# A change to a kernel

A Trainium2 kernel in raw Bass. Each change is traced through the code before it is run; then its result is given, and at the end why.

## The inputs

From the reference program:

~~~python
kernel_name = 'mk_hybrid_d2_jaxref_r8_579c6a'
~~~

The reference program's inputs, by name, type and shape:

~~~text
L0_attn_a_u: float32 [4, 1024, 128]
L0_attn_a_A_log: float32 [16]
L0_attn_a_x_proj_w: float32 [96, 128]
L0_attn_a_dt_proj_w: float32 [128, 64]
L0_attn_a_dt_proj_b: float32 [128]
L0_attn_a_D: float32 [128]
L0_attn_b_g1: float32 [128]
L0_attn_b_Wq: float32 [1024, 128]
L0_attn_b_Wkv: float32 [128, 128]
L0_attn_b_Wout: float32 [128, 1024]
L0_attn_b_g2: float32 [128]
L0_ffn_kernel: float32 [128, 128]
L0_ffn_bias: float32 [128]
L0_ffn_a: float32 [128, 16]
L0_ffn_b: float32 [16, 128]
L1_attn_a_Qw: float32 [128, 128]
L1_attn_a_Kw: float32 [128, 128]
L1_attn_a_Vw: float32 [128, 128]
L1_attn_b_Wqkv: float32 [384, 128]
L1_attn_b_bqkv: float32 [384]
L1_attn_b_Wo: float32 [128, 128]
L1_attn_b_bo: float32 [128]
L1_attn_b_wq: float32 [8]
L1_attn_b_wk: float32 [8]
L1_ffn_ln1_weight: float32 [128]
L1_ffn_ln1_bias: float32 [128]
L1_ffn_ln2_weight: float32 [128]
L1_ffn_ln2_bias: float32 [128]
L1_ffn_qkv_weight: float32 [256, 128]
L1_ffn_proj_weight: float32 [128, 128]
L1_ffn_router_weight: float32 [128, 8]
L1_ffn_moe_w1: float32 [8, 128, 512]
L1_ffn_moe_w2: float32 [8, 512, 128]
~~~

## The kernel

This version passes the check below. Parts that the changes do not touch are left out, as marked.

~~~python
from contextlib import ExitStack
import numpy as np
import concourse.bass as bass
from concourse import mybir
F32 = mybir.dt.float32
BF16 = mybir.dt.bfloat16
F16 = mybir.dt.float16
I32 = mybir.dt.int32
U32 = mybir.dt.uint32
ALU = mybir.AluOpType
ACT = mybir.ActivationFunctionType
AX = mybir.AxisListType
RMAX = bass.bass_isa.ReduceOp.max
P = 128
D = 128
BATCH, SEQ = 4, 1024
TOKENS = BATCH * SEQ
TILES = TOKENS // P
BTILES = SEQ // P
GT = 4
GROUPS = TILES // GT
EPS = 1e-5
class Chain:
    def __init__(self, eng, sem, base=0):
        self.eng, self.sem, self.base, self.n = eng, sem, base, 0
    def __call__(self, ins):
        ins.then_inc(self.sem, 1)
        self.n += 1
        self.eng.wait_ge(self.sem, self.base + self.n)
def steps(eng, n, unroll, peel, body):
    rounds = (n - peel) // unroll
    with eng.Fori(0, rounds) as i:
        for u in range(unroll):
            body(i * unroll + u, u, False)
    for g in range(rounds * unroll, n):
        body(g, g % unroll, g == n - 1)
def follows(g, ahead, count=GROUPS):
    return not isinstance(g, int) or g + ahead < count
def newton_rsqrt(eng, step, y, v, t):
    step(eng.tensor_scalar(y.bitcast(I32), v.bitcast(I32), -0.5, 1597463007.0, ALU.mult, ALU.add))
    for _ in range(3):
        step(eng.scalar_tensor_tensor(out=t, in0=y, scalar=-0.5, in1=y, op0=ALU.mult, op1=ALU.mult))
        step(eng.tensor_tensor(t, t, v, ALU.mult))
        step(eng.scalar_tensor_tensor(out=y, in0=t, scalar=1.5, in1=y, op0=ALU.add, op1=ALU.mult))
class Core:
    def __init__(self, nc, ctx):
        self.nc, self.ctx, self.sems = nc, ctx, []
        self.X = self.sb("X", [P, TILES, D])
        self.ident = self.sb("ident", [P, P])
        self.identb = self.sb("identb", [P, P], BF16)
        self.rstd = self.sb("rstd", [P, TILES])
        self.shift = self.sb("shift", [P, TILES])
        self.rstd2 = self.sb("rstd2", [P, TILES])
        self.shift2 = self.sb("shift2", [P, TILES])
        self.stats = self.sb("stats", [P, TILES, 6])
# ... lines 56 to 60 left out
    def sem(self, name):
        self.sems.append(self.nc.alloc_semaphore(name=name))
        return self.sems[-1]
# ... lines 64 to 67 left out
def load_stream(core, x):
    nc = core.nc
    loaded, made = core.sem("x_loaded"), core.sem("ident_made")
    with nc.Block() as block:
        @block.sync
        def _(sp):
            sp.dma_start(core.X[:], x.rearrange("(t p) d -> p t d", p=P)).then_inc(loaded, 16)
            sp.wait_ge(loaded, 16)
        @block.gpsimd
        def _(pool):
            pool.memset(core.ident[:], 0.0).then_inc(made, 1)
            pool.wait_ge(made, 1)
            pool.affine_select(out=core.ident[:], in_=core.ident[:], compare_op=ALU.not_equal, fill=1.0, base=0,
                               pattern=[[-1, P]], channel_multiplier=1).then_inc(made, 1)
            pool.wait_ge(made, 2)
            pool.tensor_copy(core.identb[:], core.ident[:]).then_inc(made, 1)
def store_stream(core, out):
    stored = core.sem("out_stored")
    with core.nc.Block() as block:
        @block.sync
        def _(sp):
            sp.dma_start(out.rearrange("(t p) d -> p t d", p=P), core.X[:]).then_inc(stored, 16)
            sp.wait_ge(stored, 16)
def moments(dve, step, stats, n, mean, var, t, eps):
    me, m2e, mo, m2o = (stats[:, :, k] for k in (1, 2, 4, 5))
# ... lines 93 to 95 left out
    step(dve.scalar_tensor_tensor(out=t, in0=t, scalar=n / 4.0, in1=t, op0=ALU.mult, op1=ALU.mult))
# ... lines 97 to 99 left out
def second_norm(dve, step, core, var, t):
    r2 = core.rstd2[:]
    step(dve.tensor_scalar(var, var, EPS, None, ALU.subtract))
    step(dve.tensor_tensor(var, var, core.rstd[:], ALU.mult))
    step(dve.tensor_tensor(var, var, core.rstd[:], ALU.mult))
# ... lines 105 to 120 stand in the diff
            newton_rsqrt(dve, step, core.rstd[:], var, t)
            if twice:
                step(dve.scalar_tensor_tensor(out=core.shift[:], in0=mean, scalar=-1.0, in1=core.rstd[:],
                                              op0=ALU.mult, op1=ALU.mult))
                second_norm(dve, step, core, var, t)
            scale = core.rstd2 if twice else core.rstd
            out = core.shift2 if twice else core.shift
            step(dve.scalar_tensor_tensor(out=out[:], in0=mean, scalar=-1.0, in1=scale[:], op0=ALU.mult, op1=ALU.mult))
def normalise(dve, core, out, g, last_inc=None):
    for j in range(GT):
        k = bass.ds(g * GT + j, 1)
        ins = dve.tensor_scalar(out[:, j, :], core.X[:, k, :], core.rstd[:, k], core.shift[:, k], ALU.mult, ALU.add)
    return ins
def ffn(core, name, w, bias, a_t, b):
    nc = core.nc
    with ExitStack() as ctx:
        sb = lambda n, s, dt=F32: core.sb(f"{name}_{n}", s, dt, ctx)
        ps = lambda n, s: core.ps(f"{name}_{n}", s, F32, ctx)
        sem = lambda n: core.sem(f"{name}_{n}")
        W, aT, B = sb("W", [D, D]), sb("aT", [16, D]), sb("B", [16, D])
        bias4, ones = sb("bias4", [1, GT, D]), sb("ones", [1, P])
        amax, top, scale, inv = sb("amax", [P, 1]), sb("top", [P, 1]), sb("scale", [P, 1]), sb("inv", [P, 1])
# ... lines 143 to 147 left out
        loaded, chain, absmax, allmax, ones_made, ab_made, weff_made = map(
            sem, ("loaded", "chain", "absmax", "allmax", "ones_made", "ab_made", "weff_made"))
        normed, turned, copied, product, added = map(sem, ("normed", "turned", "copied", "product", "added"))
        flat = core.X[:].rearrange("p t d -> p (t d)")
        with nc.Block() as block:
            @block.sync
            def _(sp):
                sp.dma_start(W[:], w).then_inc(loaded, 16)
                sp.dma_start(aT[:], a_t).then_inc(loaded, 16)
                sp.dma_start(B[:], b).then_inc(loaded, 16)
                for j in range(GT):
                    sp.dma_start(bias4[:, j, :], bias.rearrange("(o n) -> o n", o=1)).then_inc(loaded, 16)
            @block.gpsimd
            def _(pool):
                pool.memset(ones[:], 1.0).then_inc(ones_made, 1)
                pool.wait_ge(absmax, 1)
                pool.partition_all_reduce(top[:], amax[:], P, RMAX).then_inc(allmax, 1)
            @block.vector
            def _(dve):
                dve.sem_inc(added, 2)
                step = Chain(dve, chain)
                dve.wait_ge(loaded, 16 * 7)
                dve.tensor_reduce(amax[:], W[:], AX.X, ALU.max, apply_absolute_value=True).then_inc(absmax, 1)
                dve.wait_ge(allmax, 1)
                step(dve.reciprocal(inv[:], top[:]))
                step(dve.tensor_scalar(scale[:], top[:], 1.0 / 7.0, None, ALU.mult))
                step(dve.reciprocal(inv[:], scale[:]))
                step(dve.tensor_scalar(q[:], W[:], inv[:, 0:1], 12582912.0, ALU.mult, ALU.add))
                step(dve.tensor_scalar(q[:], q[:], 12582912.0, -8.0, ALU.subtract, ALU.max))
                step(dve.tensor_scalar(q[:], q[:], 7.0, scale[:, 0:1], ALU.min, ALU.mult))
# ... lines 178 to 184 left out
                def body(g, u, last):
                    if follows(g, 2):
                        norm(g + 2, u)
# ... lines 188 to 193 stand in the diff
                pe.sem_inc(turned, 2)
                pe.sem_inc(product, 2)
                pe.wait_ge(loaded, 16 * 7)
# ... lines 197 to 206 left out
                def body(g, u, last):
# ... lines 208 to 210 left out
                    pe.wait_ge(added, g + 1)
# ... lines 212 to 216 left out
                steps(pe, GROUPS, 2, 2, body)
            @block.scalar
            def _(act):
                act.sem_inc(copied, 2)
                def body(g, u, last):
                    act.wait_ge(turned, g + 3)
                    act.wait_ge(product, g + 1)
                    act.activation(uT[:, u, :], pT[:, u, :], ACT.Copy).then_inc(copied, 1)
                steps(act, GROUPS, 2, 0, body)
def scan_block(core, name, wbc, wdt, dtw, dtb, a_log, dvec):
    nc = core.nc
    NS = 16
    with ExitStack() as ctx:
        sb = lambda n, s, dt=F32: core.sb(f"{name}_{n}", s, dt, ctx)
        ps = lambda n, s: core.ps(f"{name}_{n}", s, F32, ctx)
        sem = lambda n: core.sem(f"{name}_{n}")
        Wbc, Wdt, Wz = sb("Wbc", [D, 96]), sb("Wdt", [D, 64]), sb("Wz", [64, D])
        zbias, dcol, A = sb("zbias", [P, 1]), sb("dcol", [P, 1]), sb("A", [P, NS])
# ... lines 235 to 238 left out
        delta, du, yT = (sb(n, [P, SEQ]) for n in ("delta", "du", "yT"))
        hi, mid, rest, rest2 = sb("hi", [96, SEQ], BF16), sb("mid", [96, SEQ], BF16), sb("rest", [96, SEQ]), sb("rest2", [96, SEQ])
        bc3 = sb("bc3", [P, SEQ], BF16)
        dA, Bs, dBu, state, yc = (sb(n, [P, 2, SEQ]) for n in ("dA", "Bs", "dBu", "state", "yc"))
# ... lines 243 to 246 left out
        s = dict(zip(names, map(sem, names)))
        flat = core.X[:].rearrange("p t d -> p (t d)")
        H = SEQ // 2
        with nc.Block() as block:
            @block.sync
            def _(sp):
                sp.dma_start(Wbc[:], wbc).then_inc(s["loaded"], 16)
                sp.dma_start(Wdt[:], wdt).then_inc(s["loaded"], 16)
                sp.dma_start(Wz[:], dtw).then_inc(s["loaded"], 16)
                sp.dma_start(zbias[:], dtb.rearrange("(d o) -> d o", o=1)).then_inc(s["loaded"], 16)
                sp.dma_start(dcol[:], dvec.rearrange("(d o) -> d o", o=1)).then_inc(s["loaded"], 16)
                sp.dma_start(A[:], a_log.rearrange("(o n) -> o n", o=1).to_broadcast([P, NS])).then_inc(s["loaded"], 16)
            @block.gpsimd
            def _(pool):
                pool.memset(sel[:], 0.0).then_inc(s["sel_made"], 1)
                for k in range(3):
                    pool.wait_ge(s["sel_made"], k + 1)
                    pool.affine_select(out=sel[0:96], in_=sel[0:96], compare_op=ALU.not_equal, fill=1.0, base=-32 * k,
                                       pattern=[[-1, 2 * NS], [0, P]], channel_multiplier=1).then_inc(s["sel_made"], 1)
                pool.sem_inc(s["multiplied"], 2)
                with pool.Fori(0, BATCH) as b:
                    def body(n, u, last):
                        it = b * NS + n
                        pool.wait_ge(s["du_made"], b + 1)
                        pool.wait_ge(s["b_copied"], it + 2)
                        pool.wait_ge(s["scanned"], it + 1)
                        pool.tensor_tensor(dBu[:, u % 2, :], Bs[:, u % 2, :], du[:], ALU.mult).then_inc(s["multiplied"], 1)
                    steps(pool, NS, 4, 0, body)
            @block.vector
            def _(dve):
                dve.sem_inc(s["scanned"], 2)
                dve.sem_inc(s["weighted"], 1)
                dve.sem_inc(s["added"], 1)
# ... lines 280 to 282 left out
                with dve.Fori(0, BATCH) as b:
# ... lines 284 to 300 left out
                    dve.tensor_tensor(delta[:], zpos[:], zexp[:], ALU.add).then_inc(s["delta_made"], 1)
                    dve.wait_ge(s["delta_made"], b + 1)
                    dve.tensor_tensor(du[:], delta[:], uT[:], ALU.mult).then_inc(s["du_made"], 1)
                    def body(n, u, last):
                        it = b * NS + n
                        dve.wait_ge(s["da_made"], it + 1)
                        dve.wait_ge(s["multiplied"], it + 3)
                        dve.tensor_tensor_scan(state[:, u % 2, :], dA[:, u % 2, :], dBu[:, u % 2, :], 0.0, ALU.mult,
                                               ALU.add).then_inc(s["scanned"], 1)
                        dve.wait_ge(s["scanned"], it + 3)
                        dve.wait_ge(s["c_made"], it + 1)
                        dve.wait_ge(s["summed"], it + 1)
                        dve.tensor_tensor(yc[:, u % 2, :], state[:, u % 2, :], pC[:], ALU.mult).then_inc(s["weighted"], 1)
                    steps(dve, NS, 4, 0, body)
# ... lines 315 to 320 stand in the diff
                act.activation(A[:], A[:], ACT.Exp).then_inc(s["a_made"], 1)
                act.wait_ge(s["a_made"], 1)
                act.activation(A[:], A[:], ACT.Copy, scale=-1.0).then_inc(s["a_made"], 1)
                act.wait_ge(s["a_made"], 2)
                act.sem_inc(s["b_copied"], 1)
                with act.Fori(0, BATCH) as b:
                    step = Chain(act, s["act_chain"], b * 2)
# ... lines 328 to 337 left out
                    step(act.activation(zexp[:], zabs[:], ACT.Exp, scale=-1.0))
                    act.activation(zexp[:], zexp[:], ACT.Ln, bias=1.0).then_inc(s["log_made"], 1)
                    def copy_b(n, u):
                        act.wait_ge(s["b_made"], b * NS + n + 1)
                        act.wait_ge(s["multiplied"], b * NS + n + 1)
                        act.activation(Bs[:, u % 2, :], pB[:], ACT.Copy).then_inc(s["b_copied"], 1)
# ... lines 344 to 353 stand in the diff
            @block.tensor
            def _(pe):
                halves = (slice(0, H), slice(H, SEQ))
                pe.sem_inc(s["summed"], 2)
# ... lines 358 to 360 left out
                with pe.Fori(0, BATCH) as b:
                    pe.wait_ge(s["normed"], b + 1)
                    pe.wait_ge(s["added"], b + 1)
# ... lines 364 to 381 left out
                    def spread_b(n):
                        pe.wait_ge(s["b_copied"], b * NS + n + 1)
# ... lines 384 to 386 left out
                    def spread_c(n):
                        pe.wait_ge(s["weighted"], b * NS + n + 1)
# ... lines 389 to 394 left out
                    def body(n, u, last):
# ... lines 396 to 399 left out
                        pe.wait_ge(s["weighted"], b * NS + n + 2)
# ... lines 401 to 410 left out
def causal_mqa(core, name, g1, wq_t, wkv_t, wout_t, g2):
    nc = core.nc
    NH, DH = 16, 64
    NQ = BTILES
    HALVES = NQ * (NQ + 1)
    HB = NH // 2
    RING, LAG = 4, 3
# ... lines 418 to 421 left out
    with ExitStack() as ctx:
        sb = lambda n, s, dt=F32: core.sb(f"{name}_{n}", s, dt, ctx)
        ps = lambda n, s: core.ps(f"{name}_{n}", s, F32, ctx)
        sem = lambda n: core.sem(f"{name}_{n}")
        Wq, Wkv, Wout = sb("Wq", [D, NH * DH]), sb("Wkv", [D, 2 * DH]), sb("Wout", [P, 8, D])
        gcol, g2row = sb("gcol", [P, 1]), sb("g2row", [P, D])
# ... lines 428 to 430 left out
        kv, V = sb("kv", [P, BTILES, 2 * DH]), sb("V", [P, BTILES, DH])
# ... lines 432 to 443 left out
        OUT = sb("OUT", [P, TILES, D])
# ... lines 445 to 449 left out
        s = dict(zip(names, map(sem, names)))
# ... lines 451 to 483 left out
        flat = {last: [u for sl in plans[last][0] for u in sl] + plans[last][1] for last in plans}
# ... lines 485 to 491 left out
        def wait_taken(eng, b, uses, n):
            q = taker(uses[n])
            count = sum(taker(u) == q for u in uses[:n + 1])
            eng.wait_ge(s[q], count if b is None else at_first[q] + b * per_row[q] + count)
# ... lines 496 to 515 left out
        def add_up(eng, b, qt, h, done):
            part, total = pT[:, h % RING], sums[:, qt % 2, h % 2]
            if h - qt * (qt + 1) < 2:
                eng.tensor_tensor(total, part, zero[:].rearrange("p (a c) -> p a c", c=1).to_broadcast([P, 2, 512]), ALU.add).then_inc(s[done], 1)
# ... lines 520 to 522 left out
        with nc.Block() as block:
            @block.sync
            def _(sp):
                sp.dma_start(Wkv[:], wkv_t).then_inc(s["loaded"], 16)
                sp.dma_start(Wq[:], wq_t).then_inc(s["loaded"], 16)
                sp.dma_start(gcol[:], g1.rearrange("(d o) -> d o", o=1)).then_inc(s["loaded"], 16)
                sp.dma_start(Wout[:], wout_t.rearrange("(j p) n -> p j n", p=P)).then_inc(s["loaded"], 16)
                sp.dma_start(g2row[:], g2.rearrange("(o d) -> o d", o=1).to_broadcast([P, D])).then_inc(s["loaded"], 16)
# ... lines 531 to 564 left out
            def _(act):
# ... lines 566 to 580 left out
                def take(b, last, qt):
                    act.wait_ge(s["pv_done"], b * HALVES + (qt + 1) * (qt + 2) + RING)
                    if qt > 0:
                        wait_taken(act, b, flat[last], flat[last].index(("B", qt - 1, 0, 1)))
# ... lines 585 to 608 left out
            def _(dve):
# ... lines 610 to 622 left out
                def side(uses, b, base, n, step):
# ... lines 624 to 629 left out
                    elif kind == "KV":
                        dve.tensor_copy(kv[:, 4 * c:4 * c + 4, :].rearrange("p t c -> p (t c)"), pX[:, n % 2]).then_inc(s["px_dve"], 1)
# ... lines 632 to 658 left out
                def scale(qt, row, part, step):
# ... lines 660 to 676 left out
                for n, (kind, qt, ahead, c) in enumerate(first_uses):
                    side(first_uses, None, 0, n, step)
                    if kind == "Q" and c == 1:
                        wait_taken(dve, None, first_uses, n)
                        for part in range(3):
                            scale(qt, 0, part, step)
                BEFORE = step.n
                def row(b, last):
                    step = Chain(dve, s["chain"], BEFORE + b * CH)
                    dve.tensor_copy(V[:], kv[:, :, DH:2 * DH]).then_inc(s["v_copied"], 1)
# ... lines 687 to 690 left out
                    for qt in range(NQ):
                        for k in range(2 * (qt + 1)):
                            if k % 2 == 1:
                                sum_even(b, qt, h - 1)
                            for key in slots[h]:
                                side(flat[last], b, base, n, step)
                                n += 1
                            for tile, ahead, part in when.get(h, []):
                                if part == 0:
                                    wait_taken(dve, b, flat[last], flat[last].index(("Q", tile, ahead, 1)))
                                scale(tile, b + ahead, part, step)
                            h += 1
# ... lines 703 to 708 stand in the diff
                    add_up(dve, b, qt, h, "summed_even")
                rows(dve, row)
            @block.tensor
            def _(pe):
# ... lines 713 to 716 left out
                def side(uses, b, base, n):
                    kind, qt, ahead, c = uses[n]
                    row = 0 if b is None else b + ahead
# ... lines 720 to 729 left out
                    elif kind == "Q":
                        wait_taken(pe, b, uses, uses.index(("U", 0, ahead, qt // 4))) if b is None or ahead else None
# ... lines 732 to 769 left out
                def row(b, last):
# ... lines 771 to 799 left out
                    for qt in range(NQ):
                        key = ("T", qt, 0, 1)
                        if qt >= EARLY:
                            wait_taken(pe, b, flat[last], flat[last].index(key))
                        for kt in range(qt + 1):
                            for half in range(2):
# ... lines 806 to 809 left out
                                for key in slots[h]:
                                    side(flat[last], b, base, n)
# ... lines 812 to 814 left out
                        values(*args)
                    if not last:
                        turn_keys(b + 1)
                    for key in tail:
# ... lines 819 to 839 stand in the diff
    SCALE = float(D) ** -0.5
    with ExitStack() as ctx:
        sb = lambda n, s, dt=F32: core.sb(f"{name}_{n}", s, dt, ctx)
        ps = lambda n, s: core.ps(f"{name}_{n}", s, F32, ctx)
        sem = lambda n: core.sem(f"{name}_{n}")
# ... lines 845 to 850 left out
        names = ("loaded hide_made normed turned u_copied q_made q_copied k_made k_copied v_made v_copied "
                 "s_made maxed scaled exped t_made t_copied o_made inverted added").split()
        s = dict(zip(names, map(sem, names)))
        with nc.Block() as block:
            @block.sync
            def _(sp):
                for t, a in ((Wq, qw), (Wk, kw), (Wv, vw)):
                    sp.dma_start(t[:], a).then_inc(s["loaded"], 16)
            @block.gpsimd
            def _(pool):
                pool.memset(hide[:], 0.0).then_inc(s["hide_made"], 1)
                pool.wait_ge(s["hide_made"], 1)
                pool.affine_select(out=hide[:], in_=hide[:], compare_op=ALU.is_ge, fill=-1e30, base=0,
                                   pattern=[[-1, P]], channel_multiplier=1).then_inc(s["hide_made"], 1)
            @block.vector
            def _(dve):
                dve.sem_inc(s["t_copied"], 1)
                dve.sem_inc(s["added"], 2)
                with dve.Fori(0, BATCH) as b:
                    for k in range(BTILES):
                        t = bass.ds(b * BTILES + k, 1)
                        ins = dve.tensor_scalar(nrm[:, bass.ts(k, D)], core.X[:, t, :].rearrange("p t d -> p (t d)"),
                                                core.rstd[:, t], core.shift[:, t], ALU.mult, ALU.add)
# ... lines 874 to 876 left out
                    def biggest(qt):
                        it = b * NQ + qt
                        dve.wait_ge(s["s_made"], it + 1)
                        dve.tensor_reduce(top[:, qt:qt + 1], pS[:, qt % 2, 0:P * (qt + 1)], AX.X, ALU.max)\
# ... lines 881 to 885 left out
                    for qt in range(NQ):
# ... lines 887 to 892 left out
                        dve.wait_ge(s["exped"], it + 3)
                        dve.reciprocal(inv[:, qt:qt + 1], rowsum[:, qt:qt + 1]).then_inc(s["inverted"], 1)
                        dve.wait_ge(s["inverted"], it + 1)
                        dve.wait_ge(s["o_made"], it + 2)
# ... lines 897 to 902 stand in the diff
                with act.Fori(0, BATCH) as b:
                    act.wait_ge(s["turned"], b + 1)
                    act.activation(uT[:], pS[:, 0, :], ACT.Copy).then_inc(s["u_copied"], 1)
                    act.wait_ge(s["q_made"], b + 1)
# ... lines 907 to 909 left out
                    for qt in range(NQ):
# ... lines 911 to 914 left out
                        act.activation(probs[:, qt % 2, 0:w], pS[:, qt % 2, 0:w], ACT.Exp, bias=ntop[:, qt:qt + 1],
                                       scale=SCALE, accum_out=rowsum[:, qt:qt + 1]).then_inc(s["exped"], 1)
            @block.tensor
            def _(pe):
# ... lines 919 to 922 left out
                with pe.Fori(0, BATCH) as b:
# ... lines 924 to 953 left out
                    for qt in range(NQ):
# ... lines 955 to 965 left out
                        pe.wait_ge(s["added"], it + 1)
# ... lines 967 to 978 left out
        self.core = core
# ... lines 980 to 986 left out
def clear_rows(core, ex):
    NZ = 20
    with ExitStack() as ctx:
        zeros = core.sb("zeros", [P, NZ * D], F32, ctx)
        made, stored = core.sem("zeros_made"), core.sem("zeros_stored")
        with core.nc.Block() as block:
            @block.vector
            def _(dve):
                dve.memset(zeros[:], 0.0).then_inc(made, 1)
            @block.sync
            def _(sp):
                sp.wait_ge(made, 1)
                n = ex.ROWS // (P * NZ)
                for k in range(n):
                    sp.dma_start(ex.rows_in[k * P * NZ:(k + 1) * P * NZ, :].rearrange("(p t) d -> p (t d)", p=P), zeros[:])\
                      .then_inc(stored, 16)
                sp.wait_ge(stored, 16 * n)
def experts(core, name, ex):
    nc = core.nc
    NE, CAP, HD, NKV, QW = ex.NE, ex.CAP, ex.HD, ex.NKV, ex.QW
    sem = lambda n: core.sem(f"{name}_{n}")
    with ExitStack() as top:
        HA = core.sb(f"{name}_HA", [P, TILES, D], F32, top)
        gate = core.sb(f"{name}_gate", [P, 2, TILES], F32, top)
# ... lines 1011 to 1017 stand in the diff
            router(core, name, ex, HA, X2, logits)
            routing(core, name, ex, logits, gate, slot_in, slot_out)
            scattered = sem("scattered")
            with nc.Block() as block:
                @block.gpsimd
                def _(pool):
                    for t in range(TILES):
                        for c in range(2):
                            pool.indirect_dma_start(
                                out=ex.rows_in, out_offset=bass.IndirectOffsetOnAxis(ap=slot_in[:, c, t:t + 1], axis=0),
                                in_=X2[:, t, :], in_offset=None).then_inc(scattered, 16)
                    pool.wait_ge(scattered, 16 * 2 * TILES)
        expert_products(core, name, ex)
        with ExitStack() as ctx:
            G = core.sb(f"{name}_G", [P, 2, TILES, D], F32, ctx)
            gathered, chain = [sem(f"gathered{c}") for c in range(4)], sem("join_chain")
            with nc.Block() as block:
                @block.gpsimd
                def _(pool):
                    for t in range(TILES):
                        for c in range(2):
                            pool.indirect_dma_start(
                                out=G[:, c, t, :], out_offset=None, in_=ex.rows_out,
                                in_offset=bass.IndirectOffsetOnAxis(ap=slot_out[:, c, t:t + 1], axis=0))\
                                .then_inc(gathered[t // 8], 16)
                    for q in gathered:
                        pool.wait_ge(q, 16 * 16)
                @block.vector
                def _(dve):
                    step = Chain(dve, chain)
                    step(dve.tensor_tensor(core.X[:], core.X[:], HA[:], ALU.add))
                    for q in range(4):
                        dve.wait_ge(gathered[q], 16 * 16)
                        for c in range(2):
                            for t in range(8 * q, 8 * q + 8):
                                ins = dve.scalar_tensor_tensor(out=core.X[:, t, :], in0=G[:, c, t, :],
# ... lines 1054 to 1059 stand in the diff
    with ExitStack() as ctx:
        sb = lambda n, s, dt=F32: core.sb(f"{name}_{n}", s, dt, ctx)
        ps = lambda n, s: core.ps(f"{name}_{n}", s, F32, ctx)
        sem = lambda n: core.sem(f"{name}_{n}")
# ... lines 1064 to 1066 left out
        QKV = sb("QKV", [P, TILES, QW])
        ATT = sb("ATT", [P, TILES, D])
        loaded, widened, bias_made, bias_kept, folded = map(sem, ("loaded", "widened", "bias_made", "bias_kept", "folded"))
        with ExitStack() as sub:
# ... lines 1071 to 1074 left out
            normed, turned, copied, product, kept = map(sem, ("q_normed", "q_turned", "q_copied", "q_product", "q_kept"))
            with nc.Block() as block:
                @block.sync
                def _(sp):
                    sp.dma_start(W[:], ex.qkv_t).then_inc(loaded, 16)
                    sp.dma_start(Wp[:], ex.proj_t).then_inc(loaded, 16)
                    sp.dma_start(wcol[:], ex.ln1_weight.rearrange("(d o) -> d o", o=1)).then_inc(loaded, 16)
                    sp.dma_start(bcol[:], ex.ln1_bias.rearrange("(d o) -> d o", o=1)).then_inc(loaded, 16)
                @block.vector
                def _(dve):
                    dve.sem_inc(kept, 2)
                    dve.wait_ge(loaded, 64)
                    dve.tensor_copy(bwide[:], bcol[:].to_broadcast([D, P])).then_inc(widened, 1)
# ... lines 1088 to 1100 left out
                    def body(g, u, last):
                        if follows(g, 2):
                            norm(g + 2, u)
                        dve.wait_ge(product, g + 3)
                        ts = bass.ds(g * GT, GT)
                        dve.tensor_tensor(QKV[:, ts, :], pY[:, u, :].rearrange("p (t c) -> p t c", c=QW),
                                          bias[:].rearrange("p (o c) -> p o c", o=1).to_broadcast([P, GT, QW]), ALU.add)\
                           .then_inc(kept, 1)
                    steps(dve, GROUPS, 2, 2, body)
                @block.tensor
                def _(pe):
# ... lines 1112 to 1123 left out
                    def body(g, u, last):
                        if not last:
                            turn(g + 1, 1 - u)
                        pe.wait_ge(copied, g + 3)
                        pe.wait_ge(kept, g + 1)
                        for j in range(GT):
                            ins = pe.matmul(pY[:, u, bass.ts(j, QW)], uT[:, u, bass.ts(j, P)], W[:], start=True, stop=True)
                        ins.then_inc(product, 1)
                    steps(pe, GROUPS, 2, 2, body)
                @block.scalar
                def _(act):
                    act.sem_inc(copied, 2)
                    def body(g, u, last):
                        act.wait_ge(turned, g + 3)
                        act.wait_ge(product, g + 1)
                        act.activation(uT[:, u, :], pT[:, u, :], ACT.Copy).then_inc(copied, 1)
                    steps(act, GROUPS, 2, 0, body)
        with ExitStack() as sub:
# ... lines 1142 to 1149 left out
            chain, multiplied, shifted, raised, weighted, spread = map(
                sem, ("a_chain", "a_multiplied", "a_shifted", "a_raised", "a_weighted", "a_spread"))
            with nc.Block() as block:
                @block.gpsimd
                def _(pool):
# ... lines 1155 to 1164 left out
                    def weigh(j, u):
                        J = bass.ds(j, 1)
                        pool.wait_ge(weighted, j + 1)
# ... lines 1168 to 1185 left out
                def _(dve):
                    dve.memset(sc[:], -1e30).then_inc(chain, 1)
                    dve.wait_ge(chain, 1)
# ... lines 1189 to 1199 left out
                    def weights(j, u, step):
# ... lines 1201 to 1203 left out
                        dve.tensor_tensor(v4(ew[:, u]), v4(ew[:, u]), wide(den[:, u]), ALU.mult).then_inc(weighted, 1)
# ... lines 1205 to 1228 left out
                def _(act):
                    with act.Fori(0, BTILES // 2) as i:
                        for u in range(2):
                            act.wait_ge(shifted, 2 * i + u + 1)
                            act.activation(ew[:, u], ew[:, u], ACT.Exp, scale=HD ** -0.5).then_inc(raised, 1)
        with ExitStack() as sub:
# ... lines 1235 to 1239 left out
            staged, turned, copied, product, kept, hidden = map(
                sem, ("p_staged", "p_turned", "p_copied", "p_product", "p_kept", "p_hidden"))
            with nc.Block() as block:
                @block.gpsimd
                def _(pool):
                    def body(g, u, last):
                        pool.wait_ge(turned, g + 1)
                        pool.tensor_copy(att[:, u], ATT[:, bass.ds(g * GT, GT), :]).then_inc(staged, 1)
                    steps(pool, GROUPS, 2, 0, body)
                @block.vector
                def _(dve):
                    dve.sem_inc(kept, 2)
                    def body(g, u, last):
                        dve.wait_ge(kept, g + 1)
                        normalise(dve, core, hid[:, u], g).then_inc(hidden, 1)
                        dve.wait_ge(hidden, g + 1)
# ... lines 1256 to 1261 stand in the diff
                    pe.sem_inc(turned, 2)
                    pe.sem_inc(product, 2)
                    def turn(g, u):
# ... lines 1265 to 1270 left out
                    def body(g, u, last):
                        if not last:
                            turn(g + 1, 1 - u)
                        pe.wait_ge(copied, g + 3)
                        pe.wait_ge(kept, g + 1)
                        for j in range(GT):
                            ins = pe.matmul(pY[:, u, bass.ts(j, P)], aT[:, u, bass.ts(j, P)], Wp[:], start=True, stop=True)
                        ins.then_inc(product, 1)
                    steps(pe, GROUPS, 2, 2, body)
                @block.scalar
                def _(act):
                    act.sem_inc(copied, 2)
                    def body(g, u, last):
                        act.wait_ge(turned, g + 3)
                        act.wait_ge(product, g + 1)
                        act.activation(aT[:, u, :], pT[:, u, :], ACT.Copy).then_inc(copied, 1)
                    steps(act, GROUPS, 2, 0, body)
def router(core, name, ex, HA, X2, logits):
    nc, NE = core.nc, ex.NE
    with ExitStack() as ctx:
        wrow, brow = (core.sb(f"{name}_{n}", [P, D], F32, ctx) for n in ("ln2w", "ln2b"))
        R = core.sb(f"{name}_R", [D, NE], F32, ctx)
# ... lines 1293 to 1296 left out
        loaded, turned, copied, product, chain, kept, made = map(
            lambda n: core.sem(f"{name}_{n}"), ("r_loaded", "r_turned", "r_copied", "r_product", "r_chain", "r_kept", "r_made"))
        wide = lambda t: t[:].rearrange("p (o d) -> p o d", o=1).to_broadcast([P, GT, D])
        with nc.Block() as block:
            @block.sync
            def _(sp):
                sp.dma_start(wrow[:], ex.ln2_weight.rearrange("(o d) -> o d", o=1).to_broadcast([P, D])).then_inc(loaded, 16)
                sp.dma_start(brow[:], ex.ln2_bias.rearrange("(o d) -> o d", o=1).to_broadcast([P, D])).then_inc(loaded, 16)
                sp.dma_start(R[:], ex.router_weight).then_inc(loaded, 16)
            @block.vector
            def _(dve):
                dve.sem_inc(kept, 2)
# ... lines 1309 to 1321 left out
                def body(g, u, last):
                    if follows(g, 2):
                        make(g + 2, u)
                    dve.wait_ge(product, g + 3)
                    dve.tensor_copy(logits[:, bass.ds(g * GT, GT), :],
                                    pL[:, u, 0:GT * NE].rearrange("p (t e) -> p t e", e=NE)).then_inc(kept, 1)
                steps(dve, GROUPS, 2, 2, body)
            @block.scalar
            def _(act):
                act.sem_inc(copied, 2)
                def body(g, u, last):
                    act.wait_ge(made, g + 1)
                    act.activation(X2[:, bass.ds(g * GT, GT), :], nrm[:, u], ACT.Copy)
                    act.wait_ge(turned, g + 3)
                    act.wait_ge(product, g + 1)
                    act.activation(xT[:, u, :], pT[:, u, :], ACT.Copy).then_inc(copied, 1)
                steps(act, GROUPS, 2, 0, body)
            @block.tensor
            def _(pe):
# ... lines 1341 to 1350 left out
                def body(g, u, last):
                    if not last:
                        turn(g + 1, 1 - u)
                    pe.wait_ge(copied, g + 3)
                    pe.wait_ge(kept, g + 1)
                    for j in range(GT):
                        ins = pe.matmul(pL[:, u, bass.ts(j, NE)], xT[:, u, bass.ts(j, P)], R[:], start=True, stop=True)
                    ins.then_inc(product, 1)
                steps(pe, GROUPS, 2, 2, body)
def routing(core, name, ex, logits, gate, slot_in, slot_out):
    nc, NE, CAP = core.nc, ex.NE, ex.CAP
    TE = TILES * NE
    with ExitStack() as ctx:
        sb = lambda n, s, dt=F32: core.sb(f"{name}_{n}", s, dt, ctx)
        before, ones = sb("before", [P, P]), sb("ones", [P, P])
# ... lines 1366 to 1374 left out
        consts, chain, shifted, raised, chosen, counted = map(
            lambda n: core.sem(f"{name}_{n}"), ("g_consts", "g_chain", "g_shifted", "g_raised", "g_chosen", "g_counted"))
        col = lambda t: t[:].rearrange("p (t o) -> p t o", o=1).to_broadcast([P, TILES, NE])
        erow = lambda t: t[:].rearrange("p (o e) -> p o e", o=1).to_broadcast([P, TILES, NE])
        with nc.Block() as block:
            @block.gpsimd
            def _(pool):
                pool.memset(ones[:], 1.0).then_inc(consts, 1)
                pool.memset(before[:], 1.0).then_inc(consts, 1)
                pool.wait_ge(consts, 2)
                pool.affine_select(out=before[:], in_=before[:], compare_op=ALU.is_gt, fill=0.0, base=0,
                                   pattern=[[1, P]], channel_multiplier=-1).then_inc(consts, 1)
                pool.iota(e8i[:], [[1, NE]], base=0, channel_multiplier=0).then_inc(consts, 1)
                pool.iota(tri[:], [[1, 2], [2 * P, TILES]], base=ex.ROWS, channel_multiplier=2).then_inc(consts, 1)
            @block.scalar
            def _(act):
                act.wait_ge(shifted, 1)
                act.activation(p[:], p[:], ACT.Exp).then_inc(raised, 1)
            @block.tensor
            def _(pe):
                pe.wait_ge(chosen, 1)
                pe.matmul(pB[:, 0:TE], before[:], sel[:].rearrange("p t e -> p (t e)"), start=True, stop=True)
                pe.matmul(pA[:, 0:TE], ones[:], sel[:].rearrange("p t e -> p (t e)"), start=True, stop=True)\
                  .then_inc(counted, 1)
# ... lines 1399 to 1543 left out
def full_attention(core, name, wqkv_t, bqkv, wo_t, bo, wq, wk):
    nc = core.nc
    NH, DH, SL, NP_ = 16, 8, 64, 8
    NQ = BTILES
# ... lines 1548 to 1551 left out
    with ExitStack() as ctx:
# ... lines 1553 to 1583 left out
        NT = len(torder)
# ... lines 1585 to 1587 left out
        with nc.Block() as block:
            @block.sync
            def _(sp):
                row = lambda a, n: a.rearrange("(o c) -> o c", o=1).to_broadcast([P, n])
                for t, a in ((W[:], wqkv_t), (Wo[:], wo_t), (bias[:], row(bqkv, C3)), (brow[:], row(bo, D)),
                             (wqr[:], row(wq, DH)), (wkr[:], row(wk, DH))):
                    sp.dma_start(t, a).then_inc(s["loaded"], 16)
            @block.gpsimd
            def _(pool):
                for t in (Q6, K6, KZ):
                    pool.memset(t[:], 0.0).then_inc(s["ones_made"], 1)
                pool.memset(V1[:], 1.0).then_inc(s["ones_made"], 1)
                pool.wait_ge(s["ones_made"], 4)
                pool.memset(k6v[:, :, 48:51], 1.0).then_inc(s["ones_made"], 1)
            @block.scalar
            def _(act):
# ... lines 1604 to 1606 left out
                with act.Fori(0, BATCH) as b:
                    act.wait_ge(s["turned"], b + 1)
                    act.activation(uT[:], p2[:, 0:2, :].rearrange("p a c -> p (a c)"), ACT.Copy).then_inc(s["u_copied"], 1)
                    for w, (v, slots) in enumerate(((q6v, QSLOT), (k6v, KSLOT))):
                        src = qkv[:, :, w * D:(w + 1) * D].rearrange("p t (h d) -> p t h d", d=DH)
# ... lines 1612 to 1628 left out
                    def take_queries(pr):
                        act.wait_ge(s["t_made"], b * NT + at[("QM", pr)] + 1)
                        act.activation(QM[:, pr % 2, :], pTb, ACT.Copy).then_inc(s["t_used"], 1)
                    take_queries(0)
                    for pr in range(NP_):
                        for j in range(2 * NQ):
# ... lines 1635 to 1637 left out
                            act.activation(PT[:, j % 4, :], p2[:, 2 * (j % 2):2 * (j % 2) + 2, :].rearrange("p a c -> p (a c)"),
                                           ACT.Exp).then_inc(s["exped"], 1)
# ... lines 1640 to 1642 left out
                        if pr > 0:
                            act.wait_ge(s["t_made"], b * NT + at[("O", pr - 1)] + 1)
                        act.activation(OT[:], pO[:], ACT.Copy).then_inc(s["o_used"], 1)
            @block.vector
            def _(dve):
                dve.sem_inc(s["s1_used"], 2)
                dve.sem_inc(s["t_used"], 1)
# ... lines 1650 to 1659 left out
                with dve.Fori(0, BATCH) as b:
# ... lines 1661 to 1678 left out
                    for w in range(2):
                        src = qkv[:, :, w * D:(w + 1) * D].rearrange("p t (h d) -> p t h d", d=DH)
# ... lines 1681 to 1686 left out
                    flat = qkv[:, :, D:2 * D]
# ... lines 1688 to 1690 left out
                    for w, v in enumerate((q6v, k6v)):
                        dve.wait_ge(s["h_cast"], b * 2 + w + 1)
                        src = qkv[:, :, w * D:(w + 1) * D].rearrange("p t (h d) -> p t h d", d=DH)
# ... lines 1694 to 1727 left out
                    def outputs(pr):
                        dve.wait_ge(s["t_made"], b * NT + at[("O", pr)] + 1)
# ... lines 1730 to 1733 left out
                        for half in range(2):
                            ins = dve.tensor_tensor(Z[:, 4 * half:4 * half + 4, 2 * pr:2 * pr + 2, :], v[:, half, :, :, 0:DH],
                                                    r[:, half].to_broadcast([P, 4, 2, DH]), ALU.mult)
                        ins.then_inc(s["t_used"], 1)
# ... lines 1738 to 1747 left out
                    for half in range(2):
                        dve.wait_ge(s["t_made"], b * NT + at[("Z", half)] + 1)
                        dve.tensor_copy(ZT[:, 4 * half:4 * half + 4, :].rearrange("p t q -> p (t q)"), pT[:])\
                           .then_inc(s["t_used"], 1)
                    xs = core.X[:, bass.ds(b * BTILES, BTILES), :]
                    step2 = s["z_made"]
                    dve.tensor_tensor(xs, xs, brow[:].rearrange("p (o d) -> p o d", o=1).to_broadcast([P, BTILES, D]),
                                      ALU.add).then_inc(step2, 1)
                    dve.wait_ge(step2, b + 1)
                    for half in range(2):
# ... lines 1758 to 1763 stand in the diff
                pe.sem_inc(s["pv_done"], 4)
                pe.wait_ge(s["loaded"], 16 * 6)
                pe.wait_ge(s["ones_made"], 5)
                q6f, k6f = Q6[:].rearrange("p t h c -> p t (h c)"), K6[:].rearrange("p t h c -> p t (h c)")
                pe.wait_ge(s["wqk_made"], 1)
                with pe.Fori(0, BATCH) as b:
# ... lines 1770 to 1784 left out
                    for pr in range(NP_):
                        for w, src in ((0, k6f), (1, q6f)):
# ... lines 1787 to 1800 left out
                    def turn(key):
                        kind, n = key
                        pe.wait_ge(s["t_used"], b * NT + at[key] + 1)
# ... lines 1804 to 1841 left out
                    for g in range(16 + AHEAD):
                        max_scores(g)
                        if g == 16:
                            turn(("QM", 0))
                            pe.wait_ge(s["t_used"], b * NT + at[("QM", 0)] + 2)
                    for pr in range(NP_):
# ... lines 1848 to 1860 left out
                        if pr < NP_ - 1:
                            pe.wait_ge(s["t_used"], b * NT + at[("QM", pr + 1)] + 2)
                    turn(("O", NP_ - 1))
                    pe.wait_ge(s["t_used"], b * NT + at[("O", NP_ - 1)] + 2)
                    turn(("Z", 0))
                    turn(("Z", 1))
                    pe.wait_ge(s["t_used"], b * NT + at[("Z", 1)] + 2)
# ... lines 1868 to 1909 left out
def program(nc, w, out, phases=tuple(range(8))):
    with ExitStack() as ctx:
        core = Core(nc, ctx)
        load_stream(core, w["x"].rearrange("b s d -> (b s) d"))
        ex = Experts(core, w)
# ... lines 1915 to 1921 stand in the diff
            elif n in (1, 3):
                ffn(core, f"ffn{n}", w["ffn_kernel"], w["ffn_bias"], w["ffn_a_t"], w["ffn_b"])
            elif n == 2:
                causal_mqa(core, "mqa", w["mqa_g1"], w["mqa_wq_t"], w["mqa_wkv_t"], w["mqa_wout_t"], w["mqa_g2"])
# ... lines 1926 to 1946 left out
~~~

## The check

Each version is built for the chip and then run in the instruction-level simulator with its race detector on. The run must end, and the outputs must be finite and agree with the reference within bounds. A version can fail by a data race, a semaphore race, a deadlock, NaN or inf, wrong values, a read of memory that it has not written, or a refusal by the build. The simulator fills memory that was never written with NaN and refuses most reads of bytes that still belong to an earlier tile.

## Change 1, to the kernel above

~~~diff
--- before.py
+++ after.py
@@ -105,16 +105,18 @@
     step(dve.tensor_scalar(var, var, EPS, None, ALU.add))
     newton_rsqrt(dve, step, r2, var, t)
     step(dve.tensor_tensor(r2, r2, core.rstd[:], ALU.mult))
+def row_moments(dve, core, src, first, n):
+    for k in range(n):
+        dve.bn_stats(core.stats[:, bass.ds(first + k, 1), :], src[:, bass.ds(first + k, 1), :])
 def stream_stats(core, name, src=None, twice=False):
-    src = core.X if src is None else src
     chain = core.sem(f"{name}_stats_chain")
     mean, var, t = (core.tmp[:, k, :] for k in range(3))
     with core.nc.Block() as block:
         @block.vector
         def _(dve):
-            with dve.Fori(0, TILES // GT) as i:
-                for u in range(GT):
-                    dve.bn_stats(core.stats[:, bass.ds(i * GT + u, 1), :], src[:, bass.ds(i * GT + u, 1), :])
+            if src is not None:
+                with dve.Fori(0, GROUPS) as g:
+                    row_moments(dve, core, src, g * GT, GT)
             step = Chain(dve, chain)
             step(dve.memset(t, 0.0))
             moments(dve, step, core.stats, D, mean, var, t, EPS)
@@ -188,6 +190,8 @@
                     dve.wait_ge(product, g + 3)
                     cols = bass.ds(g * GT * D, GT * D)
                     dve.tensor_tensor(flat[:, cols], flat[:, cols], pY[:, u, :], ALU.add).then_inc(added, 1)
+                    dve.wait_ge(added, g + 3)
+                    row_moments(dve, core, core.X, g * GT, GT)
                 steps(dve, GROUPS, 2, 2, body)
             @block.tensor
             def _(pe):
@@ -315,6 +319,8 @@
                     dve.wait_ge(s["y_turned"], b + 1)
                     cols = bass.ds(b * SEQ, SEQ)
                     dve.tensor_tensor(flat[:, cols], flat[:, cols], pM[:], ALU.add).then_inc(s["added"], 1)
+                    dve.wait_ge(s["added"], b + 2)
+                    row_moments(dve, core, core.X, b * BTILES, BTILES)
             @block.scalar
             def _(act):
                 act.wait_ge(s["loaded"], 16 * 6)
@@ -344,10 +350,10 @@
                     copy_b(0, 0)
                     act.wait_ge(s["delta_made"], b + 1)
                     def body(n, u, last):
+                        act.wait_ge(s["scanned"], b * NS + n + 1)
+                        act.activation(dA[:, u % 2, :], delta[:], ACT.Exp, scale=A[:, bass.ds(n, 1)]).then_inc(s["da_made"], 1)
                         if follows(n, 1, NS):
                             copy_b(n + 1, u + 1)
-                        act.wait_ge(s["scanned"], b * NS + n + 1)
-                        act.activation(dA[:, u % 2, :], delta[:], ACT.Exp, scale=A[:, bass.ds(n, 1)]).then_inc(s["da_made"], 1)
                     steps(act, NS, 4, 4, body)
                     act.wait_ge(s["summed"], b * NS + NS + 2)
                     act.activation(yT[:], pY[:], ACT.Copy).then_inc(s["y_copied"], 1)
@@ -703,6 +709,8 @@
                     for key in tail:
                         side(flat[last], b, base, n, step)
                         n += 1
+                    wait_taken(dve, b, flat[last], len(flat[last]) - 1)
+                    row_moments(dve, core, OUT, b * BTILES, BTILES)
                     assert last or step.n == CH
                 def sum_even(b, qt, h):
                     dve.wait_ge(s["exped"], b * HALVES + h + 3)
@@ -819,21 +827,38 @@
                         side(flat[last], b, base, n)
                         n += 1
                 rows(pe, row)
-        stream_stats(core, f"{name}_out", src=OUT)
-        chain = sem("last_chain")
+        stream_stats(core, f"{name}_out")
+        chain, weighted, added = sem("last_chain"), sem("last_weighted"), sem("last_added")
+        part = kv[:].rearrange("p (u t) c -> p u t c", u=2)
         with nc.Block() as block:
             @block.vector
             def _(dve):
-                with dve.Fori(0, GROUPS) as g:
+                def weigh(g, u):
+                    dve.wait_ge(added, g + 1)
                     for j in range(GT):
                         t = bass.ds(g * GT + j, 1)
-                        ins = dve.tensor_scalar(kv[:, j, :], OUT[:, t, :], core.rstd[:, t], core.shift[:, t], ALU.mult, ALU.add)
-                    step = Chain(dve, chain, g * 3)
-                    step(ins)
-                    step(dve.tensor_tensor(kv[:, GT:2 * GT, :], kv[:, 0:GT, :],
-                                           g2row[:].rearrange("p (o d) -> p o d", o=1).to_broadcast([P, GT, D]), ALU.mult))
+                        ins = dve.tensor_scalar(part[:, u, j, :], OUT[:, t, :], core.rstd[:, t], core.shift[:, t],
+                                                ALU.mult, ALU.add)
+                    ins.then_inc(chain, 1)
+                    dve.wait_ge(chain, g + 1)
+                    dve.tensor_tensor(part[:, u], part[:, u], g2row[:].rearrange("p (o d) -> p o d", o=1)
+                                      .to_broadcast([P, GT, D]), ALU.mult).then_inc(weighted, 1)
+                weigh(0, 0)
+                weigh(1, 1)
+                def body(g, u, last):
+                    if follows(g, 2):
+                        weigh(g + 2, u)
+                    dve.wait_ge(added, g + 3)
+                    row_moments(dve, core, core.X, g * GT, GT)
+                steps(dve, GROUPS, 2, 2, body)
+            @block.gpsimd
+            def _(pool):
+                pool.sem_inc(added, 2)
+                def body(g, u, last):
                     ts = bass.ds(g * GT, GT)
-                    step(dve.tensor_tensor(core.X[:, ts, :], core.X[:, ts, :], kv[:, GT:2 * GT, :], ALU.add))
+                    pool.wait_ge(weighted, g + 1)
+                    pool.tensor_tensor(core.X[:, ts, :], core.X[:, ts, :], part[:, u], ALU.add).then_inc(added, 1)
+                steps(pool, GROUPS, 2, 0, body)
 def causal_single(core, name, qw, kw, vw):
     nc = core.nc
     NQ = BTILES
@@ -897,6 +922,8 @@
                         x = core.X[:, bass.ds(it, 1), :].rearrange("p t d -> p (t d)")
                         dve.scalar_tensor_tensor(out=x, in0=pO[:, qt % 2, 0:D], scalar=inv[:, qt:qt + 1], in1=x,
                                                  op0=ALU.mult, op1=ALU.add).then_inc(s["added"], 1)
+                    dve.wait_ge(s["added"], b * NQ + NQ)
+                    row_moments(dve, core, core.X, b * NQ, NQ)
             @block.scalar
             def _(act):
                 act.sem_inc(s["exped"], 2)
@@ -1011,7 +1038,7 @@
         slot_in = core.sb(f"{name}_slot_in", [P, 2, TILES], U32, top)
         slot_out = core.sb(f"{name}_slot_out", [P, 2, TILES], U32, top)
         row_attention(core, name, ex, HA)
-        stream_stats(core, f"{name}_ha", src=HA)
+        stream_stats(core, f"{name}_ha")
         with ExitStack() as ctx:
             X2 = core.sb(f"{name}_X2", [P, TILES, D], F32, ctx)
             logits = core.sb(f"{name}_logits", [P, TILES, NE], F32, ctx)
@@ -1054,6 +1081,7 @@
                                                                scalar=gate[:, c, t:t + 1], in1=core.X[:, t, :],
                                                                op0=ALU.mult, op1=ALU.add)
                             step(ins)
+                        row_moments(dve, core, core.X, 8 * q, 8)
 def row_attention(core, name, ex, HA):
     nc = core.nc
     HD, NKV, QW = ex.HD, ex.NKV, ex.QW
@@ -1256,6 +1284,8 @@
                         dve.wait_ge(product, g + 3)
                         dve.tensor_tensor(HA[:, bass.ds(g * GT, GT), :], hid[:, u],
                                           pY[:, u, :].rearrange("p (t d) -> p t d", d=D), ALU.add).then_inc(kept, 1)
+                        dve.wait_ge(kept, g + 3)
+                        row_moments(dve, core, HA, g * GT, GT)
                     steps(dve, GROUPS, 2, 0, body)
                 @block.tensor
                 def _(pe):
@@ -1758,6 +1788,8 @@
                         dve.wait_ge(s["t_made"], b * NT + at[("Y", half)] + 1)
                         x4 = core.X[:, bass.ds(b * BTILES + 4 * half, 4), :]
                         dve.tensor_tensor(x4, x4, pT[:].rearrange("p (t d) -> p t d", d=D), ALU.add).then_inc(s["t_used"], 1)
+                    dve.wait_ge(s["t_used"], b * NT + NT + 1)
+                    row_moments(dve, core, core.X, b * BTILES, BTILES)
                     assert step.n == CH, (step.n, CH)
             @block.tensor
             def _(pe):
@@ -1915,7 +1947,7 @@
         if 5 in phases or 7 in phases:
             clear_rows(core, ex)
         for n in phases:
-            stream_stats(core, f"s{n}", twice=n in (2, 5, 7))
+            stream_stats(core, f"s{n}", src=core.X if n == phases[0] else None, twice=n in (2, 5, 7))
             if n == 0:
                 scan_block(core, "scan", w["scan_bc"], w["scan_dt"], w["scan_delta"], w["scan_delta_bias"],
                            w["scan_a_log"], w["scan_skip"])
~~~

### Trace

1. Hunks in order.
   - `row_moments` is new. It issues n `bn_stats` into `core.stats`. `stream_stats` runs it only when `src` is given.
   - ffn: wait on `added`, then 4 moments of `core.X` per group.
   - scan DVE: wait on `added`, then 8 moments per batch.
   - scan ACT: the `dA` exponential moves ahead of `copy_b(n + 1)`.
   - mqa row: `wait_taken`, then moments of `OUT`.
   - mqa tail: `kv` is split as `part` [P,2,4,128], and the X add moves to GpSimd with new semaphores `last_weighted` and `last_added`.
   - causal_single: wait on `added`, then 8 moments per batch.
   - `stream_stats(..._ha)` loses `src=HA`.
   - experts join: 8 moments per quarter.
   - row_attention: wait on `kept`, then moments of HA.
   - full_attention: wait on `t_used`, then moments.
   - program: `src=core.X` only for the first phase.

2. `stream_stats` without a source. `moments` reads `core.stats`, now written in an earlier block on VectorE. Could its first read see an unfinished `bn_stats`? `step(dve.memset(t, 0.0))` still comes after all of them on the same queue and is waited on. VectorE's queue is strict FIFO, as the Trainium skill's tensor engine page states, and the old code placed its moments behind the same memset. That part is unchanged in kind.

3. ffn. TOKENS/P = 32 tiles and GROUPS = 8. `dve.sem_inc(added, 2)` makes the base 2.
   - At g=0 the add raises `added` to 3, and the wait is g+3 = 3.
   - At g=4 it is 7 against 7, and at g=7 it is 10 against 10.
   - Each wait demands every add issued so far, so tiles 4g..4g+3 are complete before `bn_stats` reads them.
   - `norm(g + 2, u)` reads later groups of X only, and `core.rstd` is not written here.

4. scan DVE. `dve.sem_inc(s["added"], 1)` is the base. After batch b the count is b+2, and the wait is b+2. At b=0 that is 2, at b=3 it is 5. All of `flat[:, cols]` is complete, and the moments cover tiles 8b..8b+7, the same 1024 columns.

5. scan ACT reorder: can it lock up? Let it = 16b+n.
   - `dA(n)` waits `scanned >= it+1`. With base 2, that means it-1 scans, so scan it-2 has left slot u%2.
   - `copy_b(n+1)` then waits `multiplied >= it+2`, which with base 2 means multiply it-1, the last reader of the other `Bs` slot.
   - n=0, b=0: `scanned` 1 is met by the base. `dA(0)` runs, then copy 1 needs `b_made` 2. `spread_b(1)` needs `b_copied` 2, which is base 1 plus copy 0, done earlier.
   - n=5: `dA(5)` needs scan 3, which needs `dA(3)` and multiply 3, which needs copy 3, issued in body 2. All are earlier in ACT's order.
   - n=15: no copy; `dA(15)` needs scan 13.
   - `copy_b(n+1)` gains a dependence on scan n-2. The vector body reaches that after `yc` n-3, which needs `dA` and copies of lower index only. The middle of the PE body is left out, but its printed waits on `weighted` it+1 and it+2 concern `yc` n-1 and n, and both are now served by a `dA(n)` issued earlier than before. No cycle appears in the printed lines.

6. mqa row. `wait_taken(dve, b, flat[last], len(flat[last]) - 1)` waits for the last use of the row, counted on that use's taker. Which uses write `OUT`, and which engine takes them, stands in omitted lines, so the printed code neither proves nor refutes full coverage.

7. mqa tail. `kv` is [P,8,128], so `part[:, u]` is [P,4,128] and matches `g2row` broadcast to [P,GT,D] and `core.X[:, ts, :]`. The pool operands are all in SBUF, which GpSimd may read.
   - `added` has base 2. `weigh(0)` and `weigh(1)` wait for 1 and 2.
   - `weigh(2,0)` waits for 3, that is pool add 0, the last reader of `part[:,0]`.
   - `chain >= g+1` orders the four scalings before the in-place multiply.
   - The pool waits `weighted >= g+1`, then adds. DVE waits `added >= g+3`: 3 at g=0, 10 at g=7, each the full count through add g.
   - `steps(dve, 8, 2, 2)` runs g=0..5 in the loop and 6 and 7 peeled. `follows(6, 2)` gives 8 < 8, false, so `weigh` stops at 7. The pool runs g=0..7.
   - The closing line is `dve.wait_ge(added, g + 3)`. Whether two more semaphores fit depends on how `core.sems` is released, which is left out.

8. causal_single. The add is `dve.scalar_tensor_tensor(out=x, ...).then_inc(s["added"], 1)`, one per qt, with NQ = BTILES = 8. The base is `dve.sem_inc(s["added"], 2)`, and `pe.wait_ge(s["added"], it + 1)` uses that base. Does `dve.wait_ge(s["added"], b * NQ + NQ)` reach the last add?
   - b=0: the wait is 8. The count is 2 after the base, 8 after the adds of qt=0..5, and 10 after qt=7. The wait passes with adds 6 and 7 possibly still in flight.
   - b=1: the wait is 16, while the full count is 18. b=3: 32 against 34. It is two short in every batch.

9. Could something else cover those two? For qt=7, `dve.wait_ge(s["inverted"], it + 1)` waits on a reciprocal issued after add 6, so add 6 is covered through FIFO completion. Add 7 is the loop's last printed instruction, and after it stands only the short wait. `row_moments(dve, core, core.X, b * NQ, NQ)` then issues k=0..7, and k=7 reads tile 8b+7, exactly add 7's output, with no semaphore between.
   - The vector engine page says the pipeline drain does not make a same-engine read-after-write safe, and that AWS's compiler treats it as needing a semaphore. It also says one intervening op removed the stale read in measurement, and seven `bn_stats` intervene. The value may therefore come out right, but no wait orders the pair.
   - Each other moments site with a plain count demands the full count, which makes this one the exception. The moment of tile 8b+7 is an unordered read of X.

10. Remaining places.
   - Experts join: each c ends in `step(ins)`, which waits for the last of its 8 tiles, so the moments follow complete tiles.
   - row_attention: `kept` has base 2 and waits g+3, full at g=0 (3) and g=7 (10); it writes HA's stats, so dropping `src=HA` is matched.
   - full_attention: `t_used` has base 1 and waits b*NT+NT+1, the full count of one use per entry.
   - Program: the printed phase blocks each leave stats of all 32 tiles of X for the next.

11. Weighing. The short wait in causal_single is met in every batch of that phase, on any schedule, because the count on the semaphore is static. The forecast is that the race detector reports the write of X by add 7 against the read by `bn_stats`. The doubt is whether it credits the seven instructions between. The omitted `OUT` takers come second.

Verdict before the run: it fails with a data race (chance of passing: 12 in 100).

### Result

The version failed with a data race.

~~~text
RaceCondition: Single-core race (core 0)
READ(X) without proper synchronization with prior op WRITE(X) which is DVE instruction #1689, but this READ is only synchronized with DVE instructions through #1688.
Prior Instruction I-8831 : DVE TensorScalarPtr wait:S[single_o_made]>=R[DVE_tmp_8812] out=[dt.float32@X_set:R[DVE_tmp_8718][[4096, 128], [1, 128]]] in=[dt.float32@single_pO_set+512:[[1024, 128], [1, 128]], dt.float32@single_inv_set+7:[[8, 128], [1, 1]], dt.float32@X_set:R[DVE_tmp_8718][[4096, 128], [1, 128]]] op0=AluOpType.mult reverse0=False op1=AluOpType.add reverse1=False apply_transpose=False is_tensor_scalar_addr=False is_scalar_tensor_tensor=True is_tensor_tensor_scan=False negate_second_output=False  update:S[single_added]++1
Current Instruction I-8882 : DVE BNStats out=[dt.float32@stats_set:R[DVE_tmp_8887][[192, 128], [1, 6]]] in=[dt.float32@X_set:R[DVE_tmp_8718][[4096, 128], [1, 128]]] 
~~~

## Trying a fix

Steps 8 and 9 found this: `DVE instruction #1689` is I-8831, whose `inv` offset 7 and `single_added` mark add 7; I-8882 is the `BNStats` reading that tile, synchronized only through #1688. The wait omits the base of 2. Other printed moments sites need no such correction.

~~~diff
--- before.py
+++ after.py
@@ -923,5 +923,5 @@
                         dve.scalar_tensor_tensor(out=x, in0=pO[:, qt % 2, 0:D], scalar=inv[:, qt:qt + 1], in1=x,
                                                  op0=ALU.mult, op1=ALU.add).then_inc(s["added"], 1)
-                    dve.wait_ge(s["added"], b * NQ + NQ)
+                    dve.wait_ge(s["added"], b * NQ + NQ + 2)
                     row_moments(dve, core, core.X, b * NQ, NQ)
             @block.scalar
~~~

The wait becomes 10, 18, 26 and 34, exactly the base of 2 plus every add issued through each batch, so add 7 is complete before the moments start. The count is reachable: all eight adds stand before the wait, and none depends on anything after it. No memory is added. The remaining risk is a second fault hidden by this one, chiefly in the left-out `OUT` takers or in the later phases. Chance of passing: 87 in 100.

The patched version passed the check.

The pass confirms that counting the starting 2 removes the reported race. The patched version was not run on a chip. The patch cures the fault and keeps the whole change. It orders slightly more than it must: the first seven `bn_stats` of each batch now also wait for add 7, though only k=7 reads its tile. The try's claim about the other moments sites rests partly on left-out lines for `OUT` and `NT`.

## Why change 1 failed

The rule is the message's: a read must be synchronised with the write before it, and between two VectorE instructions queue order does not count. Before the change, `stream_stats` read X in a `Block` of its own, after the phase's block had closed; the new moments stand in the block of the adds and have only their wait.

On a chip the outcome is unclear. The vector engine page says the drain does not make a same-engine read-after-write safe, yet also that one intervening DVE op removed the measured stale read. Here seven `bn_stats` (k=0 to 6) stand between. Not run on a chip.

The trace in hindsight. The forecast was right. Step 8 decided it by counting the base of 2 against the wait. Step 9 narrowed the pair to add 7 and the k=7 read, which the message bears out. Step 8's "possibly still in flight" for add 6 was narrowed there too. Step 7 calls `dve.wait_ge(added, g + 3)` the closing line, but `row_moments(dve, core, core.X, g * GT, GT)` stands after it; its counts are right.

The result settles the doubt in step 11: the race detector does not credit the seven intervening instructions. The `OUT` coverage in step 6, the release of semaphores in step 7 and the `NT` count in step 10 rested on left-out lines. The patched version changes none of them and passes the check, which clears them for the simulator only.

To carry over. When a change adds a wait for all of a loop's increments, include any starting `sem_inc` on that semaphore in the total. Within one `Block`, a same-engine VectorE read of the last write needs a wait that covers that write, such as this full count, or an explicit drain, because queue order does not satisfy the detector.
